# A change to a kernel

A Trainium2 kernel in raw Bass. Each change is traced through the code before it is run; then its result is given, and at the end why.

## The inputs

The reference program's inputs, by name, type and shape:

~~~text
L0_attn_a_hidden_states: float32 [4, 512, 512]
L0_attn_a_Wq: float32 [512, 512]
L0_attn_a_bq: float32 [512]
L0_attn_a_Wk: float32 [512, 512]
L0_attn_a_bk: float32 [512]
L0_attn_a_Wv: float32 [512, 512]
L0_attn_a_bv: float32 [512]
L0_attn_a_Wo: float32 [512, 512]
L0_attn_a_bo: float32 [512]
L0_attn_a_truth_gate: float32 [1]
L0_attn_a_balance_gate: float32 [1]
L0_attn_a_order_gate: float32 [1]
L0_attn_a_justice_gate: float32 [1]
L0_attn_a_harmony_gate: float32 [1]
L0_attn_b_in_proj_w: float32 [1024, 512]
L0_attn_b_gate_proj_w: float32 [1024, 512]
L0_attn_b_out_proj_w: float32 [512, 1024]
L0_attn_b_conv_w: float32 [1024, 4]
L0_attn_b_conv_b: float32 [1024]
L0_attn_b_dt_w: float32 [16, 64]
L0_attn_b_dt_b: float32 [16]
L0_attn_b_A_log: float32 [16, 64]
L0_attn_b_Bp: float32 [16, 64]
L0_attn_b_Cp: float32 [16, 64]
L0_attn_b_Dp: float32 [16, 64]
L0_ffn_gate_w: float32 [512, 1536]
L0_ffn_up_w: float32 [512, 1536]
L0_ffn_down_w: float32 [1536, 512]
L0_ffn_gate_scale: float32 [1536]
L0_ffn_up_scale: float32 [1536]
L0_ffn_down_scale: float32 [512]
~~~

## The kernel

This version passes the check below. Parts that the changes do not touch are left out, as marked.

~~~python
from contextlib import ExitStack, contextmanager
import math
import concourse.bass as bass
from concourse import mybir
F32 = mybir.dt.float32
F32R = mybir.dt.float32r
I32 = mybir.dt.int32
FP8 = mybir.dt.float8e4
BF16 = mybir.dt.bfloat16
ALU = mybir.AluOpType
ACT = mybir.ActivationFunctionType
AX = mybir.AxisListType.X
P = 128
BATCH, SEQ, DM = 4, 512, 512
HEADS, HD = 16, 32
TT = SEQ // P
KT = DM // P
HG = P // HD
GROUPS = HEADS // HG
GT = HG * TT
NS = HEADS * TT
FF = 1536
FT = FF // P
INNER, HDIM, DCONV = 1024, 64, 4
MT = INNER // P
EPS = 1e-5
ORDER_STEP = 0.05 / SEQ
KSTK = 3 * HD
ROW_R = KSTK
ROW_O = KSTK + 2
KALL = KSTK + 4
LAG = 24
COLS = {}
# ... lines 34 to 39 left out
NCOL = _at
def hybrid_layers(nc, x, wq, wk, wv, wo, w_gate, w_up, w_down, w_in, w_mg, w_out, cols, rows,
                  identity, head_mask, group_mask, key_pos, out):
    ctx = ExitStack()
    with ctx:
        def sb(name, shape, dt=F32, c=ctx):
            return c.enter_context(nc.sbuf_tensor(name, shape, dt))
        bank = [ctx.enter_context(nc.psum_tensor(f"bank{i}", [P, 512], F32)) for i in range(8)]
        X = sb("X", [P, TT, DM])
# ... lines 49 to 56 left out
        negA = sb("negA", [P, MT])
        coef = sb("coef", [P, 8])
        ones32 = sb("ones32", [P, HD])
        ones_row = sb("ones_row", [HG, SEQ], F32R)
        order_hl = sb("order_hl", [HG, 2, SEQ], F32R)
        C_T, C_B, C_O, C_J, C_H, C_A, C_RA = range(7)
        att_w = wreg[:, 0:4 * KT * DM].rearrange("p (m k n) -> p m k n", m=4, k=KT)
        att_tail = wreg[:, 4 * KT * DM:]
        nT_att = att_tail[:, 0:KT * SEQ].rearrange("p (k n) -> p k n", k=KT)
        V = att_tail[:, KT * SEQ:].rearrange("p (t n) -> p t n", t=TT)
# ... lines 67 to 69 left out
        def c(name, j=0):
            return col[:, COLS[name] + j:COLS[name] + j + 1]
# ... lines 72 to 77 left out
        def move(eng, dst, src, done):
            eng.dma_start(dst.bitcast(F32), src.bitcast(F32)).then_inc(done, 16)
        @contextmanager
        def phase(name, sems, buffers):
            with ExitStack() as stack:
                ph = {n: stack.enter_context(nc.semaphore(f"{name}_{n}")) for n in sems}
# ... lines 84 to 89 left out
        LN_SEMS = ["ln_chain", "normed", "turned"]
        LN_BUFS = {"bn": ([P, TT, 6], F32), "mv": ([P, TT, 2], F32), "ln_v": ([P, TT], F32),
                   "ln_y": ([P, TT], F32), "ln_t": ([P, TT], F32), "N": ([P, TT, DM], F32)}
        def layernorm_vector(dve, ph, x_loaded=None):
# ... lines 94 to 137 left out
        def setup():
            sems = ["loaded", "staged0", "staged1", "weights", "chain", "ones", "gate_exp", "tile_done"]
            bufs = {"stage": ([P, 2, 3 * 512], F32), "body": ([P, 3 * 512], FP8), "above": ([P, 3 * 512], FP8),
                    "below": ([P, 3 * 512], FP8), "far": ([P, 3 * 512], F32), "sg": ([P, 5], F32),
                    "pos": ([HG, SEQ], F32), "o32": ([HG, SEQ], F32), "one": ([HG, SEQ], F32)}
            with phase("setup", sems, bufs) as (ph, block):
                staged = (ph["staged0"], ph["staged1"])
                @block.sync
# ... lines 146 to 161 left out
                def _(dve):
                    n = 0
                    def chained(ins):
                        nonlocal n
                        n += 1
                        ins.then_inc(ph["chain"], 1)
                        dve.wait_ge(ph["chain"], n)
                    chained(dve.memset(ones32[:, :], 1.0))
                    chained(dve.memset(ph["one"][:, :], 1.0))
                    chained(dve.tensor_copy(ones_row[:, :], ph["one"][:, :]))
# ... lines 172 to 180 left out
                    chained(dve.tensor_scalar(coef[:, C_A:C_A + 1], coef[:, C_J:C_J + 1], -1.0, 1.0,
                                              ALU.mult, ALU.add))
                    chained(dve.reciprocal(coef[:, C_RA:C_RA + 1], coef[:, C_A:C_A + 1]))
                    chained(dve.tensor_scalar(ph["o32"][:, :], ph["pos"][:, :], coef[0:HG, C_O:C_O + 1],
                                              coef[0:HG, C_RA:C_RA + 1], ALU.mult, ALU.mult))
                    chained(dve.tensor_copy(order_hl[:, 0, :], ph["o32"][:, :]))
                    chained(dve.tensor_tensor(order_hl[:, 1, :], ph["o32"][:, :],
                                              order_hl[:, 0, :].bitcast(F32), ALU.subtract))
# ... lines 189 to 206 left out
                def _(act):
                    act.wait_ge(ph["loaded"], 16 * 6)
                    g = COLS["gates"]
                    act.activation(ph["sg"][:, :], col[:, g:g + 5], ACT.Exp, scale=-1.0).then_inc(ph["gate_exp"], 1)
                    a = COLS["A_log"]
                    act.activation(negA[:, :], col[:, a:a + MT], ACT.Exp).then_inc(ph["gate_exp"], 1)
        def attention(b):
            order = [f"v{t}" for t in range(TT)] + ["q0", "k0", "s0"]
            for g in range(GROUPS):
                if g < GROUPS - 1:
                    order += [f"q{g + 1}", f"k{g + 1}", f"s{g + 1}"]
                order += [f"r{g}"]
            order += [f"o{t}" for t in range(TT)]
            place = {"v0": 0, "v1": 1, "v2": 2, "v3": 3, "q0": 4, "k0": 6, "s0": 7,
                     "o0": 0, "o1": 1, "o2": 2, "o3": 3}
            PROB = 5
            def at(name):
                return bank[place.get(name, PROB)]
            def score_bank(n):
                return bank[n % 3]
            def diff_bank(n):
                return bank[3 + n % 2]
            sems = LN_SEMS + ["x_in", "nt_act", "nt_dve", "filled", "v_act", "v_dve",
                              "q_ready", "k_ready", "k2_ready", "dk_ready", "mean_w", "high", "low",
                              "const_rows", "stk0", "stk1", "score", "maxed", "exped", "ent", "diff", "diff_act",
                              "diff_dve", "prob_mm", "prob", "pv", "heads_out", "chain", "stat_read", "lns", "shift", "shift_h",
                              "shift_l", "shift_rows", "xb", "x_out"]
            bufs = dict(LN_BUFS)
            bufs |= {"k32": ([P, SEQ], F32), "tmp": ([P, 6, SEQ], F32R), "Qs": ([P, 3, HG, SEQ], F32R),
# ... lines 236 to 241 left out
            with phase("att", sems, bufs) as (ph, block):
                OT = ph["N"]
                q32, dk, k2 = ph["N"][:, 1, :], ph["N"][:, 2, :], ph["N"][:, 3, :]
                QH, QL, KH, KL, DH, DL = range(6)
                def stacked(eng, g):
                    eng.wait_ge((ph["stk0"], ph["stk1"])[g % 2], 16 * 9 * HG * (g // 2 + 1))
                def filled(eng, name):
                    eng.wait_ge(ph["filled"], order.index(name) + 1)
                @block.sync
                def _(sp):
                    for t in range(TT):
                        sp.dma_start(X[:, t, :], x[b, t * P:(t + 1) * P, :]).then_inc(ph["x_in"], 16)
                    for buf in range(3):
                        for dst, src in ((ph["Ks"][ROW_R:ROW_R + 1, buf], ones_row[:, :]),
                                         (ph["Ks"][ROW_R + 1:ROW_R + 2, buf], ones_row[:, :]),
                                         (ph["Ks"][ROW_O:ROW_O + 1, buf], order_hl[:, 0, :]),
                                         (ph["Ks"][ROW_O + 1:ROW_O + 2, buf], order_hl[:, 1, :]),
                                         (ph["Qs"][ROW_O:ROW_O + 1, buf], ones_row[:, :]),
                                         (ph["Qs"][ROW_O + 1:ROW_O + 2, buf], ones_row[:, :])):
                            move(sp, dst, src, ph["const_rows"])
                    def stack_up(g):
                        if g >= 2:
                            sp.wait_ge(ph["diff"], GT * (g - 1))
                        if g >= 3:
                            sp.wait_ge(ph["prob_mm"], GT * (g - 2))
                        sp.wait_ge(ph["high"], 3 * (g + 1))
                        sp.wait_ge(ph["low"], 3 * (g + 1))
                        for h in range(HG):
                            hs = slice(HD * h, HD * (h + 1))
                            for dst, parts in ((ph["Qs"][:, g % 3, h], (QH, QH, QL)), (ph["Ks"][:, g % 3, h], (KH, KL, KH)),
                                               (ph["Ds"][:, g % 2, h], (DH, DL, DH))):
                                for i, part in enumerate(parts):
                                    move(sp, dst[HD * i:HD * (i + 1)], ph["tmp"][hs, part, :],
                                         (ph["stk0"], ph["stk1"])[g % 2])
                    def shift_rows(g):
                        sp.wait_ge(ph["shift_h"], g + 1)
                        sp.wait_ge(ph["shift_l"], g + 1)
                        move(sp, ph["Qs"][ROW_R:ROW_R + 1, g % 3], ph["rh"][:, :], ph["shift_rows"])
                        move(sp, ph["Qs"][ROW_R + 1:ROW_R + 2, g % 3], ph["rl"][:, :], ph["shift_rows"])
                    stack_up(0)
                    for g in range(GROUPS):
                        if g + 1 < GROUPS:
                            stack_up(g + 1)
                        shift_rows(g)
                    sp.wait_ge(ph["shift_rows"], 32 * GROUPS)
                @block.tensor
                def _(pe):
                    layernorm_turn(pe, ph)
                    pe.wait_ge(ph["nt_act"], 2)
                    pe.wait_ge(ph["nt_dve"], 2)
                    for t in range(TT):
                        for k in range(KT):
                            last = pe.matmul(at(f"v{t}")[:, :], nT_att[:, k, t * P:(t + 1) * P],
                                             att_w[:, 2, k, :], start=(k == 0), stop=(k == KT - 1))
                        last.then_inc(ph["filled"], 1)
                    reader = None
                    def take_shared():
                        if reader:
                            pe.wait_ge(*reader)
                    def project(g, name, m):
                        nonlocal reader
                        if g:
                            take_shared()
                            reader = (ph["q_ready"] if name == "q" else ph["k_ready"], g + 1)
                        for k in range(KT):
                            last = pe.matmul(at(f"{name}{g}")[:, :], att_w[:, m, k, g * P:(g + 1) * P],
                                             nT_att[:, k, :], start=(k == 0), stop=(k == KT - 1))
                        last.then_inc(ph["filled"], 1)
                    def key_stats(g):
                        nonlocal reader
                        pe.wait_ge(ph["k2_ready"], g + 1)
                        pe.wait_ge(ph["q_ready"], g + 1)
                        pe.wait_ge(ph["mean_w"], g + 1)
                        if g:
                            take_shared()
                            reader = (ph["stat_read"], g + 1)
                        to = at(f"s{g}")
                        for t in range(TT):
                            pe.matmul(to[:, HG * t:HG * (t + 1)], k2[:, t * P:(t + 1) * P], gmask[:, :],
                                      start=True, stop=True)
                            last = pe.matmul(to[:, GT + HG * t:GT + HG * (t + 1)], q32[:, t * P:(t + 1) * P],
                                             ph["meanw"][:, g, :], start=True, stop=True)
                        last.then_inc(ph["filled"], 1)
                    project(0, "q", 0)
                    project(0, "k", 1)
                    key_stats(0)
                    for n in range(NS + LAG + 1):
                        g, i = divmod(n, GT)
                        if n < NS:
# ... lines 331 to 337 left out
                                pe.wait_ge(ph["ent"], n - 2)
                            pe.matmul(score_bank(n)[:, :], ph["Qs"][0:KSTK, g % 3, h, t * P:(t + 1) * P],
                                      ph["Ks"][0:KSTK, g % 3, h, :], start=True, stop=True).then_inc(ph["score"], 1)
                            if n >= 2:
                                pe.wait_ge(ph["diff_act"] if n % 2 == 0 else ph["diff_dve"], n // 2)
                            pe.matmul(diff_bank(n)[:, :], ph["Qs"][0:KSTK, g % 3, h, t * P:(t + 1) * P],
                                      ph["Ds"][:, g % 2, h, :], start=True, stop=True).then_inc(ph["diff"], 1)
                        m = n - LAG
                        if 0 <= m < NS:
                            gm, im = divmod(m, GT)
                            h, k = divmod(im, TT)
                            if m == 0:
                                pe.wait_ge(ph["const_rows"], 16 * 18)
                            if im == 0:
                                pe.wait_ge(ph["shift_rows"], 32 * (gm + 1))
                            take_shared()
                            reader = (ph["prob"], m + 1)
                            pe.matmul(bank[PROB][:, :], ph["Ks"][0:KALL, gm % 3, h, k * P:(k + 1) * P],
                                      ph["Qs"][0:KALL, gm % 3, h, :], start=True, stop=True).then_inc(ph["prob_mm"], 1)
                        m -= 1
# ... lines 358 to 366 left out
                                      stop=(k == TT - 1), tile_position=(0, HD * h))
                            pe.matmul(bank[7][hs, :], ones32[:, :], ph["PT"][:, m % 2, :], start=(k == 0),
                                      stop=(k == TT - 1), tile_position=(0, HD * h)).then_inc(ph["pv"], 1)
                        if n >= GT and i == 3 and g <= GROUPS:
                            gr = g - 1
                            pe.wait_ge(ph["shift"], gr + 1)
                            take_shared()
                            reader = (ph["shift_l"], gr + 1)
                            pe.transpose(at(f"r{gr}")[0:GT, 0:P], ph["r"][:, :], ident[:, :])\
                                .then_inc(ph["filled"], 1)
                        if g + 1 < GROUPS:
                            if i == 5:
                                project(g + 1, "q", 0)
                            if i == 7:
                                project(g + 1, "k", 1)
                            if i == 10:
                                key_stats(g + 1)
                    pe.wait_ge(ph["heads_out"], GROUPS)
                    pe.wait_ge(ph["ent"], NS)
# ... lines 386 to 393 left out
                def _(act):
                    act.preload_act_table_set("natural_log_exp_and_others")
                    for k in (0, 2):
                        act.wait_ge(ph["turned"], k + 1)
                        act.activation(nT_att[:, k, :], bank[k][:, :], ACT.Copy).then_inc(ph["nt_act"], 1)
                    for t in (0, 2):
                        filled(act, f"v{t}")
                        act.activation(V[:, t, :], at(f"v{t}")[:, :], ACT.Copy)\
                            .then_inc(ph["v_act"], 1)
                    def key(g):
                        filled(act, f"k{g}")
                        if g >= 1:
                            act.wait_ge(ph["low"], 3 * g)
                            act.wait_ge(ph["k2_ready"], g)
                        act.activation(ph["k32"][:, :], at(f"k{g}")[:, :], ACT.Identity, bias=c("bk", g),
                                       accum_out=ph["ksum"][:, g:g + 1]).then_inc(ph["k_ready"], 1)
                    key(0)
                    for n in range(NS + LAG):
                        g, i = divmod(n, GT)
                        if g + 1 < GROUPS and i == 8:
                            key(g + 1)
                        if n < NS:
                            act.wait_ge(ph["maxed"], n + 1)
                            if n >= 2:
                                act.wait_ge(ph["ent"], n - 1)
                            act.activation(ph["E"][:, n % 2, :], score_bank(n)[:, :], ACT.Exp,
                                           bias=ph["nmax"][:, n:n + 1], accum_out=ph["Z"][:, n:n + 1])\
                                .then_inc(ph["exped"], 1)
                            if n % 2 == 0:
                                act.wait_ge(ph["diff"], n + 1)
                                act.activation(diff_bank(n)[:, :], diff_bank(n)[:, :], ACT.Abs,
                                               accum_out=ph["Ab"][:, n:n + 1]).then_inc(ph["diff_act"], 1)
                        if n >= GT and i == 1 and g <= GROUPS:
                            gr = g - 1
# ... lines 428 to 431 left out
                            act.activation(kn, ph["stat"][:, gr, 0], ACT.Ln).then_inc(ph["lns"], 1)
                            act.wait_ge(ph["lns"], 3 * gr + 2)
                            act.activation(ph["w"][:, 2, :], ph["w"][:, 1, :], ACT.Exp, scale=0.5).then_inc(ph["lns"], 1)
                        if n >= GT and i == 4 and g <= GROUPS:
                            gr = g - 1
                            filled(act, f"r{gr}")
                            if gr >= 1:
                                act.wait_ge(ph["shift_rows"], 32 * gr)
                            act.activation(ph["rh"][:, :], at(f"r{gr}")[0:GT, 0:P], ACT.Copy)\
                                .then_inc(ph["shift_h"], 1)
                        m = n - LAG
                        if m >= 0:
                            act.wait_ge(ph["prob_mm"], m + 1)
                            if m >= 2:
                                act.wait_ge(ph["pv"], m - 1)
                            act.activation(ph["PT"][:, m % 2, :], bank[PROB][:, :], ACT.Exp,
                                           scale=coef[:, C_A:C_A + 1]).then_inc(ph["prob"], 1)
                @block.vector
                def _(dve):
                    layernorm_vector(dve, ph, ph["x_in"])
                    for k in (1, 3):
                        dve.wait_ge(ph["turned"], k + 1)
                        dve.tensor_copy(nT_att[:, k, :], bank[k][:, :]).then_inc(ph["nt_dve"], 1)
                    for t in (1, 3):
                        filled(dve, f"v{t}")
                        dve.tensor_copy(V[:, t, :], at(f"v{t}")[:, :])\
                            .then_inc(ph["v_dve"], 1)
                    def query(g):
                        filled(dve, f"q{g}")
                        if g >= 1:
                            dve.wait_ge(ph["low"], 3 * g)
                        else:
                            dve.wait_ge(ph["turned"], KT)
                        dve.tensor_scalar(q32, at(f"q{g}")[:, :], c("bq", g), 1 / math.sqrt(HD),
                                          ALU.add, ALU.mult).then_inc(ph["q_ready"], 1)
                        dve.wait_ge(ph["q_ready"], g + 1)
                        if g >= 1:
                            stacked(dve, g - 1)
                        dve.tensor_copy(ph["tmp"][:, QH, :], q32).then_inc(ph["high"], 1)
                    def key(g):
                        dve.wait_ge(ph["k_ready"], g + 1)
                        dve.tensor_scalar(ph["meanw"][:, g, :], gmask[:, :], ph["ksum"][:, g:g + 1], 1 / SEQ,
                                          ALU.mult, ALU.mult).then_inc(ph["mean_w"], 1)
                        dve.tensor_copy(ph["tmp"][:, KH, :], ph["k32"][:, :]).then_inc(ph["high"], 1)
                        dve.wait_ge(ph["dk_ready"], g + 1)
                        dve.tensor_copy(ph["tmp"][:, DH, :], dk).then_inc(ph["high"], 1)
                    def stats(g):
                        filled(dve, f"s{g}")
                        src = at(f"s{g}")[:, 0:2 * GT].rearrange("p (m t h) -> p m t h", m=2, t=TT)
                        dve.tensor_scalar(ph["stat"][:, g, 0], src[:, 0], 1e-18, None, ALU.max)\
                            .then_inc(ph["chain"], 1)
                        dve.tensor_copy(ph["stat"][:, g, 1], src[:, 1]).then_inc(ph["stat_read"], 1)
                    query(0)
                    key(0)
                    stats(0)
                    chain = 1
                    for n in range(NS + LAG + 2):
                        g, i = divmod(n, GT)
                        if g + 1 < GROUPS:
                            if i == 6:
                                query(g + 1)
                            if i == 9:
                                key(g + 1)
                            if i == 11:
                                stats(g + 1)
                                chain += 1
                        if n < NS:
                            dve.wait_ge(ph["score"], n + 1)
                            dve.tensor_reduce(ph["nmax"][:, n:n + 1], score_bank(n)[:, :], AX, ALU.max, negate=True)\
                                .then_inc(ph["maxed"], 1)
                        if 1 <= n <= NS:
# ... lines 503 to 505 left out
                                                     scalar=ph["nmax"][:, m:m + 1], in1=ph["E"][:, m % 2, :],
                                                     op0=ALU.add, op1=ALU.mult, accum_out=ph["U"][:, m:m + 1])\
                                .then_inc(ph["ent"], 1)
                            if m % 2 == 1:
                                dve.wait_ge(ph["diff"], m + 1)
                                dve.tensor_reduce(ph["Ab"][:, m:m + 1], diff_bank(m)[:, :], AX, ALU.add,
                                                  apply_absolute_value=True).then_inc(ph["diff_dve"], 1)
                        if n >= GT and i == 1 and g <= GROUPS:
                            gr = g - 1
                            s = slice(gr * GT, (gr + 1) * GT)
                            w = ph["w"]
                            def chained(ins):
                                nonlocal chain
                                chain += 1
                                ins.then_inc(ph["chain"], 1)
                                dve.wait_ge(ph["chain"], chain)
                            def k_(j):
                                return coef[:, j:j + 1]
# ... lines 524 to 538 left out
                            chained(dve.scalar_tensor_tensor(out=acc, in0=ph["Ab"][:, s], scalar=k_(C_H), in1=acc,
                                                             op0=ALU.mult, op1=ALU.add))
# ... lines 541 to 554 left out
                        if m >= 0 and m % GT == GT - 1:
                            gm = m // GT
                            dve.wait_ge(ph["pv"], m + 1)
                            dve.reciprocal(ph["rz"][:, :], bank[7][:, :]).then_inc(ph["chain"], 1)
                            chain += 1
                            dve.wait_ge(ph["chain"], chain)
                            dve.tensor_tensor(OT[:, gm, :], bank[6][:, :], ph["rz"][:, :], ALU.mult)\
                                .then_inc(ph["chain"], 1)
                            chain += 1
                            dve.wait_ge(ph["chain"], chain)
                            dve.tensor_scalar(OT[:, gm, :], OT[:, gm, :], c("bv", gm), None, ALU.add)\
                                .then_inc(ph["heads_out"], 1)
                    for t in range(TT):
                        filled(dve, f"o{t}")
# ... lines 569 to 589 left out
                            pool.tensor_tensor(ph["tmp"][:, lo, :], full, ph["tmp"][:, hi, :].bitcast(F32),
                                               ALU.subtract).then_inc(ph["low"], 1)
# ... lines 592 to 603 left out
                def _(sp):
                    load_next(sp, ph["next_w"])
                    if store_to is not None:
                        for t in range(TT):
                            sp.wait_ge(ph["x_out"], t + 1)
                            sp.dma_start(out[store_to, t * P:(t + 1) * P, :], X[:, t, :]).then_inc(ph["stored"], 16)
                        sp.wait_ge(ph["stored"], 16 * TT)
                        sp.wait_ge(ph["next_w"], 16 * 4)
                    else:
                        sp.wait_ge(ph["next_w"], 16 * 3)
# ... lines 614 to 836 left out
                def _(pool):
                    for s in range(2):
                        pool.memset(ph["pj"][:, s, 0:DCONV - 1], 0.0).then_inc(ph["pads"], 1)
                    for j in range(MT):
                        pool.wait_ge(ph["sig"], j + 1)
                        pool.tensor_tensor(ph["Xs"][:, j, :], ph["cv"][:, j % 2, :], ph["sg"][:, j % 2, :], ALU.mult)\
                            .then_inc(ph["act_x"], 1)
                    pool.wait_ge(ph["act_x"], MT)
                    for j in range(MT):
                        if j >= 2:
                            pool.wait_ge(ph["comb"], j - 1)
                        pool.tensor_scalar(ph["sk"][:, j % 2, :], ph["Xs"][:, j, :], c("Dp", j), None, ALU.mult)\
                            .then_inc(ph["skip"], 1)
# ... lines 850 to 855 left out
def kernel(**inputs):
# ... lines 857 to 860 left out
    A, B, C = "L0_attn_a_", "L0_attn_b_", "L0_ffn_"
    def columns(v, width):
        return v.reshape(width, P).T
    conv_w = a[B + "conv_w"].reshape(MT, P, DCONV).transpose(1, 0, 2).reshape(P, MT * DCONV)
    gates = [a[A + g + "_gate"] for g in ("truth", "balance", "order", "justice", "harmony")]
    cols = np.concatenate(
        [columns(a[A + "bq"], KT), columns(a[A + "bk"], KT), columns(a[A + "bv"], KT),
         columns(a[C + "gate_scale"], FT), columns(a[C + "up_scale"], FT), conv_w,
         columns(a[B + "conv_b"], MT), columns(a[B + "dt_w"], MT),
         columns(np.repeat(a[B + "dt_b"], HDIM), MT)]
# ... lines 871 to 873 left out
    i = np.arange(P)
    arrays = {
        "x": a[A + "hidden_states"],
        "wq": a[A + "Wq"].T, "wk": a[A + "Wk"].T, "wv": a[A + "Wv"].T, "wo": a[A + "Wo"].T,
        "w_gate": a[C + "gate_w"], "w_up": a[C + "up_w"], "w_down": a[C + "down_w"],
        "w_in": a[B + "in_proj_w"].T, "w_mg": a[B + "gate_proj_w"].T, "w_out": a[B + "out_proj_w"].T,
        "cols": cols, "rows": rows,
        "identity": np.eye(P, dtype=np.float32),
        "head_mask": (i[:, None] // HDIM == i[None, :] // HDIM).astype(np.float32),
        "group_mask": (i[:, None] // HD == np.arange(HG)[None, :]).astype(np.float32),
        "key_pos": np.tile((np.arange(SEQ) * ORDER_STEP).astype(np.float32), (HG, 1)),
    }
    arrays = {k: np.ascontiguousarray(v) for k, v in arrays.items()}
    nc = bacc.Bacc("TRN2", target_bir_lowering=False, num_devices=1)
    args = [nc.dram_tensor(k, v.shape, mybir.dt.from_np(v.dtype), kind="ExternalInput").ap()
            for k, v in arrays.items()]
    out = nc.dram_tensor("out", (BATCH, SEQ, DM), F32, kind="ExternalOutput").ap()
# ... lines 891 to 894 left out
~~~

## The check

Each version is built for the chip and then run in the instruction-level simulator with its race detector on. The run must end, and the outputs must be finite and agree with the reference within bounds. A version can fail by a data race, a semaphore race, a deadlock, NaN or inf, wrong values, a read of memory that it has not written, or a refusal by the build. The simulator fills memory that was never written with NaN and refuses most reads of bytes that still belong to an earlier tile.

## Change 1, to the kernel above

~~~diff
--- before.py
+++ after.py
@@ -57,8 +57,8 @@
         negA = sb("negA", [P, MT])
         coef = sb("coef", [P, 8])
         ones32 = sb("ones32", [P, HD])
-        ones_row = sb("ones_row", [HG, SEQ], F32R)
-        order_hl = sb("order_hl", [HG, 2, SEQ], F32R)
+        ones_row = sb("ones_row", [3 * HG, SEQ], F32R)
+        order_hl = sb("order_hl", [3 * HG, 2, SEQ], F32R)
         C_T, C_B, C_O, C_J, C_H, C_A, C_RA = range(7)
         att_w = wreg[:, 0:4 * KT * DM].rearrange("p (m k n) -> p m k n", m=4, k=KT)
         att_tail = wreg[:, 4 * KT * DM:]
@@ -139,7 +139,7 @@
             sems = ["loaded", "staged0", "staged1", "weights", "chain", "ones", "gate_exp", "tile_done"]
             bufs = {"stage": ([P, 2, 3 * 512], F32), "body": ([P, 3 * 512], FP8), "above": ([P, 3 * 512], FP8),
                     "below": ([P, 3 * 512], FP8), "far": ([P, 3 * 512], F32), "sg": ([P, 5], F32),
-                    "pos": ([HG, SEQ], F32), "o32": ([HG, SEQ], F32), "one": ([HG, SEQ], F32)}
+                    "pos": ([3 * HG, SEQ], F32), "o32": ([3 * HG, SEQ], F32), "one": ([3 * HG, SEQ], F32)}
             with phase("setup", sems, bufs) as (ph, block):
                 staged = (ph["staged0"], ph["staged1"])
                 @block.sync
@@ -181,8 +181,8 @@
                     chained(dve.tensor_scalar(coef[:, C_A:C_A + 1], coef[:, C_J:C_J + 1], -1.0, 1.0,
                                               ALU.mult, ALU.add))
                     chained(dve.reciprocal(coef[:, C_RA:C_RA + 1], coef[:, C_A:C_A + 1]))
-                    chained(dve.tensor_scalar(ph["o32"][:, :], ph["pos"][:, :], coef[0:HG, C_O:C_O + 1],
-                                              coef[0:HG, C_RA:C_RA + 1], ALU.mult, ALU.mult))
+                    chained(dve.tensor_scalar(ph["o32"][:, :], ph["pos"][:, :], coef[0:3 * HG, C_O:C_O + 1],
+                                              coef[0:3 * HG, C_RA:C_RA + 1], ALU.mult, ALU.mult))
                     chained(dve.tensor_copy(order_hl[:, 0, :], ph["o32"][:, :]))
                     chained(dve.tensor_tensor(order_hl[:, 1, :], ph["o32"][:, :],
                                               order_hl[:, 0, :].bitcast(F32), ALU.subtract))
@@ -211,25 +211,23 @@
                     a = COLS["A_log"]
                     act.activation(negA[:, :], col[:, a:a + MT], ACT.Exp).then_inc(ph["gate_exp"], 1)
         def attention(b):
-            order = [f"v{t}" for t in range(TT)] + ["q0", "k0", "s0"]
+            order = ["q0", "k0"] + [f"v{t}" for t in range(TT)] + ["s0"]
             for g in range(GROUPS):
                 if g < GROUPS - 1:
                     order += [f"q{g + 1}", f"k{g + 1}", f"s{g + 1}"]
                 order += [f"r{g}"]
             order += [f"o{t}" for t in range(TT)]
+            PROJ, PROB = 4, 5
             place = {"v0": 0, "v1": 1, "v2": 2, "v3": 3, "q0": 4, "k0": 6, "s0": 7,
                      "o0": 0, "o1": 1, "o2": 2, "o3": 3}
-            PROB = 5
             def at(name):
-                return bank[place.get(name, PROB)]
+                return bank[place.get(name, PROB if name[0] == "r" else PROJ)]
             def score_bank(n):
                 return bank[n % 3]
-            def diff_bank(n):
-                return bank[3 + n % 2]
             sems = LN_SEMS + ["x_in", "nt_act", "nt_dve", "filled", "v_act", "v_dve",
                               "q_ready", "k_ready", "k2_ready", "dk_ready", "mean_w", "high", "low",
                               "const_rows", "stk0", "stk1", "score", "maxed", "exped", "ent", "diff", "diff_act",
-                              "diff_dve", "prob_mm", "prob", "pv", "heads_out", "chain", "stat_read", "lns", "shift", "shift_h",
+                              "diff_dve", "prob_mm", "prob", "pv", "heads_out", "chain", "stat_read", "lns", "rz_ready", "shift", "shift_h",
                               "shift_l", "shift_rows", "xb", "x_out"]
             bufs = dict(LN_BUFS)
             bufs |= {"k32": ([P, SEQ], F32), "tmp": ([P, 6, SEQ], F32R), "Qs": ([P, 3, HG, SEQ], F32R),
@@ -244,21 +242,18 @@
                 q32, dk, k2 = ph["N"][:, 1, :], ph["N"][:, 2, :], ph["N"][:, 3, :]
                 QH, QL, KH, KL, DH, DL = range(6)
                 def stacked(eng, g):
-                    eng.wait_ge((ph["stk0"], ph["stk1"])[g % 2], 16 * 9 * HG * (g // 2 + 1))
+                    eng.wait_ge((ph["stk0"], ph["stk1"])[g % 2], 16 * 9 * (g // 2 + 1))
                 def filled(eng, name):
                     eng.wait_ge(ph["filled"], order.index(name) + 1)
                 @block.sync
                 def _(sp):
                     for t in range(TT):
                         sp.dma_start(X[:, t, :], x[b, t * P:(t + 1) * P, :]).then_inc(ph["x_in"], 16)
-                    for buf in range(3):
-                        for dst, src in ((ph["Ks"][ROW_R:ROW_R + 1, buf], ones_row[:, :]),
-                                         (ph["Ks"][ROW_R + 1:ROW_R + 2, buf], ones_row[:, :]),
-                                         (ph["Ks"][ROW_O:ROW_O + 1, buf], order_hl[:, 0, :]),
-                                         (ph["Ks"][ROW_O + 1:ROW_O + 2, buf], order_hl[:, 1, :]),
-                                         (ph["Qs"][ROW_O:ROW_O + 1, buf], ones_row[:, :]),
-                                         (ph["Qs"][ROW_O + 1:ROW_O + 2, buf], ones_row[:, :])):
-                            move(sp, dst, src, ph["const_rows"])
+                    def const_rows():
+                        for dst, row0, src in (("Ks", ROW_R, ones_row[:, :]), ("Ks", ROW_R + 1, ones_row[:, :]),
+                                               ("Ks", ROW_O, order_hl[:, 0, :]), ("Ks", ROW_O + 1, order_hl[:, 1, :]),
+                                               ("Qs", ROW_O, ones_row[:, :]), ("Qs", ROW_O + 1, ones_row[:, :])):
+                            move(sp, ph[dst][row0:row0 + 1], src, ph["const_rows"])
                     def stack_up(g):
                         if g >= 2:
                             sp.wait_ge(ph["diff"], GT * (g - 1))
@@ -266,19 +261,19 @@
                             sp.wait_ge(ph["prob_mm"], GT * (g - 2))
                         sp.wait_ge(ph["high"], 3 * (g + 1))
                         sp.wait_ge(ph["low"], 3 * (g + 1))
-                        for h in range(HG):
-                            hs = slice(HD * h, HD * (h + 1))
-                            for dst, parts in ((ph["Qs"][:, g % 3, h], (QH, QH, QL)), (ph["Ks"][:, g % 3, h], (KH, KL, KH)),
-                                               (ph["Ds"][:, g % 2, h], (DH, DL, DH))):
-                                for i, part in enumerate(parts):
-                                    move(sp, dst[HD * i:HD * (i + 1)], ph["tmp"][hs, part, :],
-                                         (ph["stk0"], ph["stk1"])[g % 2])
+                        for dst, parts in ((ph["Qs"][:, g % 3], (QH, QH, QL)), (ph["Ks"][:, g % 3], (KH, KL, KH)),
+                                           (ph["Ds"][:, g % 2], (DH, DL, DH))):
+                            for i, part in enumerate(parts):
+                                move(sp, dst[HD * i:HD * (i + 1)],
+                                     ph["tmp"][:, part, :],
+                                     (ph["stk0"], ph["stk1"])[g % 2])
                     def shift_rows(g):
                         sp.wait_ge(ph["shift_h"], g + 1)
                         sp.wait_ge(ph["shift_l"], g + 1)
                         move(sp, ph["Qs"][ROW_R:ROW_R + 1, g % 3], ph["rh"][:, :], ph["shift_rows"])
                         move(sp, ph["Qs"][ROW_R + 1:ROW_R + 2, g % 3], ph["rl"][:, :], ph["shift_rows"])
                     stack_up(0)
+                    const_rows()
                     for g in range(GROUPS):
                         if g + 1 < GROUPS:
                             stack_up(g + 1)
@@ -289,32 +284,16 @@
                     layernorm_turn(pe, ph)
                     pe.wait_ge(ph["nt_act"], 2)
                     pe.wait_ge(ph["nt_dve"], 2)
-                    for t in range(TT):
-                        for k in range(KT):
-                            last = pe.matmul(at(f"v{t}")[:, :], nT_att[:, k, t * P:(t + 1) * P],
-                                             att_w[:, 2, k, :], start=(k == 0), stop=(k == KT - 1))
-                        last.then_inc(ph["filled"], 1)
-                    reader = None
-                    def take_shared():
-                        if reader:
-                            pe.wait_ge(*reader)
-                    def project(g, name, m):
-                        nonlocal reader
-                        if g:
-                            take_shared()
-                            reader = (ph["q_ready"] if name == "q" else ph["k_ready"], g + 1)
-                        for k in range(KT):
+                    def project(g, name, m, ks=range(KT)):
+                        for k in ks:
                             last = pe.matmul(at(f"{name}{g}")[:, :], att_w[:, m, k, g * P:(g + 1) * P],
                                              nT_att[:, k, :], start=(k == 0), stop=(k == KT - 1))
-                        last.then_inc(ph["filled"], 1)
+                        if k == KT - 1:
+                            last.then_inc(ph["filled"], 1)
                     def key_stats(g):
-                        nonlocal reader
                         pe.wait_ge(ph["k2_ready"], g + 1)
                         pe.wait_ge(ph["q_ready"], g + 1)
                         pe.wait_ge(ph["mean_w"], g + 1)
-                        if g:
-                            take_shared()
-                            reader = (ph["stat_read"], g + 1)
                         to = at(f"s{g}")
                         for t in range(TT):
                             pe.matmul(to[:, HG * t:HG * (t + 1)], k2[:, t * P:(t + 1) * P], gmask[:, :],
@@ -324,6 +303,11 @@
                         last.then_inc(ph["filled"], 1)
                     project(0, "q", 0)
                     project(0, "k", 1)
+                    for t in range(TT):
+                        for k in range(KT):
+                            last = pe.matmul(at(f"v{t}")[:, :], nT_att[:, k, t * P:(t + 1) * P],
+                                             att_w[:, 2, k, :], start=(k == 0), stop=(k == KT - 1))
+                        last.then_inc(ph["filled"], 1)
                     key_stats(0)
                     for n in range(NS + LAG + 1):
                         g, i = divmod(n, GT)
@@ -338,20 +322,18 @@
                                 pe.wait_ge(ph["ent"], n - 2)
                             pe.matmul(score_bank(n)[:, :], ph["Qs"][0:KSTK, g % 3, h, t * P:(t + 1) * P],
                                       ph["Ks"][0:KSTK, g % 3, h, :], start=True, stop=True).then_inc(ph["score"], 1)
-                            if n >= 2:
-                                pe.wait_ge(ph["diff_act"] if n % 2 == 0 else ph["diff_dve"], n // 2)
-                            pe.matmul(diff_bank(n)[:, :], ph["Qs"][0:KSTK, g % 3, h, t * P:(t + 1) * P],
-                                      ph["Ds"][:, g % 2, h, :], start=True, stop=True).then_inc(ph["diff"], 1)
                         m = n - LAG
                         if 0 <= m < NS:
                             gm, im = divmod(m, GT)
                             h, k = divmod(im, TT)
                             if m == 0:
-                                pe.wait_ge(ph["const_rows"], 16 * 18)
+                                pe.wait_ge(ph["const_rows"], 16 * 6)
                             if im == 0:
                                 pe.wait_ge(ph["shift_rows"], 32 * (gm + 1))
-                            take_shared()
-                            reader = (ph["prob"], m + 1)
+                            if im == (3 - LAG) % GT + 1 and gm < GROUPS - 1:
+                                pe.wait_ge(ph["shift_l"], gm + 2)
+                            elif m >= 1:
+                                pe.wait_ge(ph["prob"], m)
                             pe.matmul(bank[PROB][:, :], ph["Ks"][0:KALL, gm % 3, h, k * P:(k + 1) * P],
                                       ph["Qs"][0:KALL, gm % 3, h, :], start=True, stop=True).then_inc(ph["prob_mm"], 1)
                         m -= 1
@@ -367,19 +349,29 @@
                                       stop=(k == TT - 1), tile_position=(0, HD * h))
                             pe.matmul(bank[7][hs, :], ones32[:, :], ph["PT"][:, m % 2, :], start=(k == 0),
                                       stop=(k == TT - 1), tile_position=(0, HD * h)).then_inc(ph["pv"], 1)
+                        if n < NS:
+                            h, t = divmod(i, TT)
+                            if n >= 1:
+                                pe.wait_ge(ph["diff_act"] if n % 2 else ph["diff_dve"], (n + 1) // 2)
+                            pe.matmul(bank[3][:, :], ph["Qs"][0:KSTK, g % 3, h, t * P:(t + 1) * P],
+                                      ph["Ds"][:, g % 2, h, :], start=True, stop=True).then_inc(ph["diff"], 1)
                         if n >= GT and i == 3 and g <= GROUPS:
                             gr = g - 1
                             pe.wait_ge(ph["shift"], gr + 1)
-                            take_shared()
-                            reader = (ph["shift_l"], gr + 1)
+                            if n > LAG:
+                                pe.wait_ge(ph["prob"], n - LAG + 1)
                             pe.transpose(at(f"r{gr}")[0:GT, 0:P], ph["r"][:, :], ident[:, :])\
                                 .then_inc(ph["filled"], 1)
                         if g + 1 < GROUPS:
-                            if i == 5:
-                                project(g + 1, "q", 0)
-                            if i == 7:
-                                project(g + 1, "k", 1)
-                            if i == 10:
+                            if i == 4:
+                                pe.wait_ge(ph["stat_read"], g + 1)
+                            if i in (4, 5):
+                                project(g + 1, "q", 0, range(2 * (i - 4), 2 * (i - 3)))
+                            if i == 6:
+                                pe.wait_ge(ph["q_ready"], g + 2)
+                            if i in (6, 7):
+                                project(g + 1, "k", 1, range(2 * (i - 6), 2 * (i - 5)))
+                            if i == 11:
                                 key_stats(g + 1)
                     pe.wait_ge(ph["heads_out"], GROUPS)
                     pe.wait_ge(ph["ent"], NS)
@@ -396,10 +388,6 @@
                     for k in (0, 2):
                         act.wait_ge(ph["turned"], k + 1)
                         act.activation(nT_att[:, k, :], bank[k][:, :], ACT.Copy).then_inc(ph["nt_act"], 1)
-                    for t in (0, 2):
-                        filled(act, f"v{t}")
-                        act.activation(V[:, t, :], at(f"v{t}")[:, :], ACT.Copy)\
-                            .then_inc(ph["v_act"], 1)
                     def key(g):
                         filled(act, f"k{g}")
                         if g >= 1:
@@ -408,6 +396,10 @@
                         act.activation(ph["k32"][:, :], at(f"k{g}")[:, :], ACT.Identity, bias=c("bk", g),
                                        accum_out=ph["ksum"][:, g:g + 1]).then_inc(ph["k_ready"], 1)
                     key(0)
+                    for t in (0, 2):
+                        filled(act, f"v{t}")
+                        act.activation(V[:, t, :], at(f"v{t}")[:, :], ACT.Copy)\
+                            .then_inc(ph["v_act"], 1)
                     for n in range(NS + LAG):
                         g, i = divmod(n, GT)
                         if g + 1 < GROUPS and i == 8:
@@ -421,7 +413,7 @@
                                 .then_inc(ph["exped"], 1)
                             if n % 2 == 0:
                                 act.wait_ge(ph["diff"], n + 1)
-                                act.activation(diff_bank(n)[:, :], diff_bank(n)[:, :], ACT.Abs,
+                                act.activation(bank[3][:, :], bank[3][:, :], ACT.Abs,
                                                accum_out=ph["Ab"][:, n:n + 1]).then_inc(ph["diff_act"], 1)
                         if n >= GT and i == 1 and g <= GROUPS:
                             gr = g - 1
@@ -446,16 +438,20 @@
                                 act.wait_ge(ph["pv"], m - 1)
                             act.activation(ph["PT"][:, m % 2, :], bank[PROB][:, :], ACT.Exp,
                                            scale=coef[:, C_A:C_A + 1]).then_inc(ph["prob"], 1)
+                            if m % GT == GT - 1:
+                                act.wait_ge(ph["pv"], m + 1)
+                                if m >= GT:
+                                    act.wait_ge(ph["heads_out"], m // GT)
+                                act.activation(ph["rz"][:, :], bank[7][:, :], ACT.Ln).then_inc(ph["rz_ready"], 1)
+                                act.wait_ge(ph["rz_ready"], 2 * (m // GT) + 1)
+                                act.activation(ph["rz"][:, :], ph["rz"][:, :], ACT.Exp, scale=-1.0)\
+                                    .then_inc(ph["rz_ready"], 1)
                 @block.vector
                 def _(dve):
                     layernorm_vector(dve, ph, ph["x_in"])
                     for k in (1, 3):
                         dve.wait_ge(ph["turned"], k + 1)
                         dve.tensor_copy(nT_att[:, k, :], bank[k][:, :]).then_inc(ph["nt_dve"], 1)
-                    for t in (1, 3):
-                        filled(dve, f"v{t}")
-                        dve.tensor_copy(V[:, t, :], at(f"v{t}")[:, :])\
-                            .then_inc(ph["v_dve"], 1)
                     def query(g):
                         filled(dve, f"q{g}")
                         if g >= 1:
@@ -483,6 +479,10 @@
                         dve.tensor_copy(ph["stat"][:, g, 1], src[:, 1]).then_inc(ph["stat_read"], 1)
                     query(0)
                     key(0)
+                    for t in (1, 3):
+                        filled(dve, f"v{t}")
+                        dve.tensor_copy(V[:, t, :], at(f"v{t}")[:, :])\
+                            .then_inc(ph["v_dve"], 1)
                     stats(0)
                     chain = 1
                     for n in range(NS + LAG + 2):
@@ -492,9 +492,15 @@
                                 query(g + 1)
                             if i == 9:
                                 key(g + 1)
-                            if i == 11:
+                            if i == 12:
                                 stats(g + 1)
                                 chain += 1
+                        if 1 <= n <= NS:
+                            m = n - 1
+                            if m % 2 == 1:
+                                dve.wait_ge(ph["diff"], m + 1)
+                                dve.tensor_reduce(ph["Ab"][:, m:m + 1], bank[3][:, :], AX, ALU.add,
+                                                  apply_absolute_value=True).then_inc(ph["diff_dve"], 1)
                         if n < NS:
                             dve.wait_ge(ph["score"], n + 1)
                             dve.tensor_reduce(ph["nmax"][:, n:n + 1], score_bank(n)[:, :], AX, ALU.max, negate=True)\
@@ -506,10 +512,6 @@
                                                      scalar=ph["nmax"][:, m:m + 1], in1=ph["E"][:, m % 2, :],
                                                      op0=ALU.add, op1=ALU.mult, accum_out=ph["U"][:, m:m + 1])\
                                 .then_inc(ph["ent"], 1)
-                            if m % 2 == 1:
-                                dve.wait_ge(ph["diff"], m + 1)
-                                dve.tensor_reduce(ph["Ab"][:, m:m + 1], diff_bank(m)[:, :], AX, ALU.add,
-                                                  apply_absolute_value=True).then_inc(ph["diff_dve"], 1)
                         if n >= GT and i == 1 and g <= GROUPS:
                             gr = g - 1
                             s = slice(gr * GT, (gr + 1) * GT)
@@ -555,14 +557,21 @@
                         if m >= 0 and m % GT == GT - 1:
                             gm = m // GT
                             dve.wait_ge(ph["pv"], m + 1)
-                            dve.reciprocal(ph["rz"][:, :], bank[7][:, :]).then_inc(ph["chain"], 1)
-                            chain += 1
+                            dve.wait_ge(ph["rz_ready"], 2 * (gm + 1))
+                            heads = OT[:, gm, :]
+                            dve.tensor_tensor(heads, bank[7][:, :], ph["rz"][:, :], ALU.mult)\
+                                .then_inc(ph["chain"], 1)
+                            dve.wait_ge(ph["chain"], chain + 1)
+                            dve.scalar_tensor_tensor(out=heads, in0=heads, scalar=-2.0,
+                                                     in1=ph["rz"][:, :], op0=ALU.add, op1=ALU.mult)\
+                                .then_inc(ph["chain"], 1)
+                            dve.wait_ge(ph["chain"], chain + 2)
+                            dve.scalar_tensor_tensor(out=heads, in0=bank[6][:, :], scalar=-1.0,
+                                                     in1=heads, op0=ALU.mult, op1=ALU.mult)\
+                                .then_inc(ph["chain"], 1)
+                            chain += 3
                             dve.wait_ge(ph["chain"], chain)
-                            dve.tensor_tensor(OT[:, gm, :], bank[6][:, :], ph["rz"][:, :], ALU.mult)\
-                                .then_inc(ph["chain"], 1)
-                            chain += 1
-                            dve.wait_ge(ph["chain"], chain)
-                            dve.tensor_scalar(OT[:, gm, :], OT[:, gm, :], c("bv", gm), None, ALU.add)\
+                            dve.tensor_scalar(heads, heads, c("bv", gm), None, ALU.add)\
                                 .then_inc(ph["heads_out"], 1)
                     for t in range(TT):
                         filled(dve, f"o{t}")
@@ -861,10 +870,12 @@
     A, B, C = "L0_attn_a_", "L0_attn_b_", "L0_ffn_"
     def columns(v, width):
         return v.reshape(width, P).T
+    def feature_first(w):
+        return w.reshape((GROUPS, HG, HD) + w.shape[1:]).swapaxes(1, 2).reshape(w.shape)
     conv_w = a[B + "conv_w"].reshape(MT, P, DCONV).transpose(1, 0, 2).reshape(P, MT * DCONV)
     gates = [a[A + g + "_gate"] for g in ("truth", "balance", "order", "justice", "harmony")]
     cols = np.concatenate(
-        [columns(a[A + "bq"], KT), columns(a[A + "bk"], KT), columns(a[A + "bv"], KT),
+        [columns(feature_first(a[A + "bq"]), KT), columns(feature_first(a[A + "bk"]), KT), columns(a[A + "bv"], KT),
          columns(a[C + "gate_scale"], FT), columns(a[C + "up_scale"], FT), conv_w,
          columns(a[B + "conv_b"], MT), columns(a[B + "dt_w"], MT),
          columns(np.repeat(a[B + "dt_b"], HDIM), MT)]
@@ -874,14 +885,14 @@
     i = np.arange(P)
     arrays = {
         "x": a[A + "hidden_states"],
-        "wq": a[A + "Wq"].T, "wk": a[A + "Wk"].T, "wv": a[A + "Wv"].T, "wo": a[A + "Wo"].T,
+        "wq": feature_first(a[A + "Wq"]).T, "wk": feature_first(a[A + "Wk"]).T, "wv": a[A + "Wv"].T, "wo": a[A + "Wo"].T,
         "w_gate": a[C + "gate_w"], "w_up": a[C + "up_w"], "w_down": a[C + "down_w"],
         "w_in": a[B + "in_proj_w"].T, "w_mg": a[B + "gate_proj_w"].T, "w_out": a[B + "out_proj_w"].T,
         "cols": cols, "rows": rows,
         "identity": np.eye(P, dtype=np.float32),
         "head_mask": (i[:, None] // HDIM == i[None, :] // HDIM).astype(np.float32),
-        "group_mask": (i[:, None] // HD == np.arange(HG)[None, :]).astype(np.float32),
-        "key_pos": np.tile((np.arange(SEQ) * ORDER_STEP).astype(np.float32), (HG, 1)),
+        "group_mask": (i[:, None] % HG == np.arange(HG)[None, :]).astype(np.float32),
+        "key_pos": np.tile((np.arange(SEQ) * ORDER_STEP).astype(np.float32), (3 * HG, 1)),
     }
     arrays = {k: np.ascontiguousarray(v) for k, v in arrays.items()}
     nc = bacc.Bacc("TRN2", target_bir_lowering=False, num_devices=1)
~~~

### Trace

1. Hunks in diff order.
 - `ones_row`, `order_hl`, `pos`, `o32`, `one`: 4 partitions become 12; `key_pos` is tiled 12 times.
 - `order`: q0 and k0 come before v0..v3. `at()` sends r to bank 5 and later q/k/s to bank 4. `diff_bank` goes; diff uses bank 3. Semaphore `rz_ready` is new.
 - Sync: `stacked` counts 16*9 per group; `const_rows()` makes 6 moves after `stack_up(0)`; `stack_up` makes 9 moves.
 - Tensor: `project` takes `ks`; `take_shared` goes; v matmuls follow q0/k0; the prob wait is rewritten; the diff matmul moves below prob and pv; projections run at i = 4..7, key_stats at 11.
 - Scalar: v copies after `key(0)`; Abs on bank 3; Ln and Exp into `rz`.
 - Vector: v copies after `key(0)`; stats at 12; diff reduce before the score max; Newton step for the heads.
 - Host: `feature_first` on wq, bq, wk, bk; `group_mask` by `% HG`.

2. Do the moves keep their shapes? `ph[dst][row0:row0 + 1]` is 1 x 3 x 4 x 512 = 6144 elements, and `ones_row` is 12 x 512 = 6144. In `stack_up`, `dst[HD * i:HD * (i + 1)]` is 32 x 4 x 512 and `ph["tmp"][:, part, :]` is 128 x 512, equal counts. With partition p = 4d + h, the flat order d, h, s is the same on both sides.

3. Does the host permutation give p = 4d + h? `reshape((GROUPS, HG, HD)...).swapaxes(1, 2)` puts feature before head within each group of 128. `i % HG` selects head h, so `meanw` and the k2 sums stay per head. V and the bank 6 slices `hs` keep the old order with unpermuted `wv`. Consistent.

4. Semaphore totals: 3 destinations x 3 parts x 16 = 144 per group, matching `16 * 9`; `const_rows` gives 6 x 16 = 96, matching `16 * 6`.

5. Does `order` match issue order? The tensor queue issues q0, k0, v0..v3, s0; then q1, k1, s1 in g = 0; r0 at n = 19; q2 from n = 20; and so on to r3 at n = 67. The list reads the same. `project` increments only when `k == KT - 1`, once per projection.

6. Bank 4: q1 waits `stat_read` 1. That follows `query(0)` on the Vector engine, which had to finish before key_stats(0) by `q_ready` 1. k1 waits `q_ready` 2. s1 waits `mean_w` 2, issued after the `k_ready` 2 wait, so k1 is read out. q2 waits `stat_read` 2. Each reader is covered.

7. Bank 3: the first diff overwrites v3. Once `mean_w` implied the v copies by queue order; now the copies follow `key(0)`. Whether lines 331 to 337 wait on `v_dve` is left out, so no finding rests there. For n = 1 the wait is `diff_act` 1 (diff 0); n = 2 waits `diff_dve` 1 (diff 1); n = 3 waits `diff_act` 2 (diff 2). Every previous reader is covered.

8. Bank 5: does r1 overwrite an unread prob? At n = 35 the transpose waits `prob` 35 - 24 + 1 = 12, so m = 11 has been read. The next prob, m = 12 at n = 36, has im = 12; `(3 - LAG) % GT + 1` is (-21) % 16 + 1 = 12, so it waits `shift_l` 2 instead of `prob`. The bank is safe if that wait can be met.

9. Can it be met? The Tensor iteration n = 36 (g = 2, i = 4) now issues: score 36; `pe.wait_ge(ph["shift_l"], gm + 2)` = 2; prob 12; pv 11; only then diff 36. While it stands at the wait, diffs 0..35 have been issued, so `diff` is at most 36.

10. What produces `shift_l` 2? It is the low part of r1, incremented in left-out lines. The high part is printed: ACT's `act.activation(ph["rh"][:, :], at(f"r{gr}")[0:GT, 0:P], ACT.Copy)` with `shift_h`, at i == 4, thus n = 36, gr = 1. `rl` is the companion of `rh` in the split sent to rows ROW_R and ROW_R + 1; as with `tmp`, whose low part is `full` minus `hi`, the remainder needs `rh` first. The exact wait is unseen, but no other printed line produces `rh`.

11. What stands before that Copy in ACT's iteration 36? n is even, so `act.wait_ge(ph["diff"], n + 1)` = 37 comes first, then Abs on bank 3, and only later the `i == 4` block. The Trainium skill states ScalarE is strict FIFO, so the Copy cannot go ahead. `diff` 37 comes from diff 36, which stands behind the `shift_l` wait on the tensor queue. The skill allows only weight loads to be pulled ahead there; matmuls stay in program order.

12. The cycle: PE waits `shift_l` 2; that needs `rh` of r1 from ACT; ACT waits `diff` 37; that needs PE past the wait. Was it present before? The old code issued diff 36 directly after score 36, ahead of the prob block, so ACT reached its Copy. Moving diff below prob and pv closes the cycle.

13. Is it reached earlier, at r0? At n = 20, m = -4, no prob is issued, so PE passes to diff 20 and ACT to its Copy. At n = 24, `shift_rows` 32 depends on r0, served by then. The first stop is n = 36 in batch 0.

14. Could an earlier stop come from ACT's new `act.wait_ge(ph["pv"], m + 1)`? Its first trip is m = 15, n = 39, after the stop. PE's pv 15 at n = 40 needs `prob` 16, incremented before that wait, so it adds no cycle of its own.

15. The reciprocal: rz = exp(-ln Z); heads become Z·rz, then (Z·rz - 2)·rz, then -PV times that, which is PV·rz·(2 - Z·rz), one Newton step. The three `chain` increments match `chain += 3`. Each instruction has at most one PSUM tensor input.

16. Weighing: the layout change, bank plan and counts close. The cycle at n = 36 depends on program order rather than timing, so it is met on every schedule, subject only to the unseen `shift_l` line using `rh`. The forecast is a deadlock in the first attention call.

Verdict before the run: it deadlocks (chance of passing: 8 in 100).

### Result

The version deadlocked.

~~~text
DeadlockException: Deadlock detected!
simulate(): machine quiescent with 44 timeline(s) still parked — deadlock:
  core 0 I-1381: parked on SemWait { wait: SyncWait { sync_type: semaphore, id: 131, ant_name: Some("att_diff"), wait_mode: sem_ge_imm, wait_value: Some(37), wait_reg: None }, receive_overhead_ns: 8 }
  core 0 I-2009: parked on SemWait { wait: SyncWait { sync_type: semaphore, id: 143, ant_name: Some("att_shift_h"), wait_mode: sem_ge_imm, wait_value: Some(2), wait_reg: None }, receive_overhead_ns: 11 }
  core 0 I-2309: parked on SemWait { wait: SyncWait { sync_type: semaphore, id: 118, ant_name: Some("att_k_ready"), wait_mode: sem_ge_imm, wait_value: Some(4), wait_reg: None }, receive_overhead_ns: 8 }
  core 0 I-405: parked on SemWait { wait: SyncWait { sync_type: semaphore, id: 143, ant_name: Some("att_shift_h"), wait_mode: sem_ge_imm, wait_value: Some(2), wait_reg: None }, receive_overhead_ns: 0 }
  core 0 I-742: parked on SemWait { wait: SyncWait { sync_type: semaphore, id: 144, ant_name: Some("att_shift_l"), wait_mode: sem_ge_imm, wait_value: Some(2), wait_reg: None }, receive_overhead_ns: 29 }
[cut]
~~~

## Trying a fix

Steps 9 to 12 found it: I-1381 is ACT's `diff` 37 wait and I-742 PE's `shift_l` 2 wait at n = 36. I-2009, likely Vector, and I-405, likely SP, wait for `shift_h` 2. Diff 36 must again precede the prob block, as before the change.

~~~diff
--- before.py
+++ after.py
@@ -323,4 +323,8 @@
                             pe.matmul(score_bank(n)[:, :], ph["Qs"][0:KSTK, g % 3, h, t * P:(t + 1) * P],
                                       ph["Ks"][0:KSTK, g % 3, h, :], start=True, stop=True).then_inc(ph["score"], 1)
+                            if n >= 1:
+                                pe.wait_ge(ph["diff_act"] if n % 2 else ph["diff_dve"], (n + 1) // 2)
+                            pe.matmul(bank[3][:, :], ph["Qs"][0:KSTK, g % 3, h, t * P:(t + 1) * P],
+                                      ph["Ds"][:, g % 2, h, :], start=True, stop=True).then_inc(ph["diff"], 1)
                         m = n - LAG
                         if 0 <= m < NS:
@@ -350,10 +354,4 @@
                             pe.matmul(bank[7][hs, :], ones32[:, :], ph["PT"][:, m % 2, :], start=(k == 0),
                                       stop=(k == TT - 1), tile_position=(0, HD * h)).then_inc(ph["pv"], 1)
-                        if n < NS:
-                            h, t = divmod(i, TT)
-                            if n >= 1:
-                                pe.wait_ge(ph["diff_act"] if n % 2 else ph["diff_dve"], (n + 1) // 2)
-                            pe.matmul(bank[3][:, :], ph["Qs"][0:KSTK, g % 3, h, t * P:(t + 1) * P],
-                                      ph["Ds"][:, g % 2, h, :], start=True, stop=True).then_inc(ph["diff"], 1)
                         if n >= GT and i == 3 and g <= GROUPS:
                             gr = g - 1
~~~

Diff 36 then waits only for Vector's reduce of diff 35, which opens iteration 36, so ACT passes `diff` 37 and copies `rh`. The single diff bank keeps its waits. The new risk is a cycle through the earlier diff wait; at n = 40 Vector reduces diff 39 before needing the heads, so pv 15 still issues. Left-out waits, such as those on `v_dve`, remain the main doubt. Chance of passing: 85 in 100.

The patched version passed the check.

The pass bears out that issuing diff 36 ahead of the `shift_l` wait ends the deadlock; the patched version was not run on a chip. It cures the fault, and at n = 52 too. It gives up the placing of diff behind prob and pv; the single bank 3 and the rest stay. The try's "must again precede the prob block" is too strong: by the code, placing ACT's Copy ahead of its diff wait would break the cycle too.

## Why change 1 failed

The deciding rule is program order: a wait holds back every later matmul on the Tensor queue, and the Scalar engine cannot pass a wait of its own. It comes from the code, with the Trainium skill's PSUM page (its section on engine and sequencer instructions).

The Scalar order already stood in the first passing kernel. What protected it was that each diff was issued right after its score. A chip would likely hang too, since the skill's hang page names unsatisfiable semaphore waits as a cause; not run.

The trace in hindsight. The forecast was right. Steps 9 to 12 decided it, and they hold. Step 10 rested on the left-out `shift_l` line and said so; the parked `shift_h` waits fit its inference without naming their engine. Step 7 left the `v_dve` order to unprinted lines. The patched version leaves that order as it is and passed with the race detector on. Beyond the trace, the failing version would meet the same pattern at n = 52 (m = 28, im = 12, `shift_l` 3), had it got so far; not run. At n = 68 it would not, because n is past NS = 64 and the Scalar diff wait is skipped.

To carry over. When an instruction is moved behind another wait in its queue, check every engine whose work must come before that wait is met, directly or through other engines: none of them may wait, ahead of that work in its own queue, for a count that needs the moved instruction.
